# A change to a kernel

A Trainium2 kernel in raw Bass. Each change is traced through the code before it is run; then its result is given, and at the end why.

## The inputs

From the reference program:

~~~python
kernel_name = 'mk_xattn_ffn_d2_seqx_r4_8ca3ec'
~~~

The reference program's inputs, by name, type and shape:

~~~text
x: float32 [64, 128, 256]
ctx_1024: float32 [64, 128, 256]
L0_xattn_Wq: float32 [256, 256]
L0_xattn_bq: float32 [256]
L0_xattn_Wk: float32 [256, 256]
L0_xattn_bk: float32 [256]
L0_xattn_Wv: float32 [256, 256]
L0_xattn_bv: float32 [256]
L0_xattn_Wo: float32 [256, 256]
L0_xattn_bo: float32 [256]
L0_ffn_ln1_w: float32 [256]
L0_ffn_ln1_b: float32 [256]
L0_ffn_ln2_w: float32 [256]
L0_ffn_ln2_b: float32 [256]
L0_ffn_smha_sim: float32 [256, 8]
L0_ffn_smha_gates: float32 [8]
L0_ffn_q_proj: float32 [8, 256, 128]
L0_ffn_k_proj: float32 [8, 256, 128]
L0_ffn_v_proj: float32 [8, 256, 128]
L0_ffn_o_proj: float32 [8, 128, 256]
L0_ffn_moe_sim: float32 [256, 8]
L0_ffn_moe_gates: float32 [8]
L0_ffn_w1: float32 [8, 256, 256]
L0_ffn_w2: float32 [8, 256, 256]
L1_xattn_Wq: float32 [256, 256]
L1_xattn_bq: float32 [256]
L1_xattn_Wk: float32 [256, 256]
L1_xattn_bk: float32 [256]
L1_xattn_Wv: float32 [256, 256]
L1_xattn_bv: float32 [256]
L1_xattn_Wo: float32 [256, 256]
L1_xattn_bo: float32 [256]
L1_ffn_router_w: float32 [8, 256]
L1_ffn_router_b: float32 [8]
L1_ffn_expert_w: float32 [8, 256, 256]
L1_ffn_expert_b: float32 [8, 256]
~~~

## The kernel

This version passes the check below. Parts that the changes do not touch are left out, as marked.

~~~python
from collections import namedtuple
from contextlib import ExitStack
import numpy as np
import concourse.bass as bass
from concourse import mybir
F32 = mybir.dt.float32
F32R = mybir.dt.float32r
BF16 = mybir.dt.bfloat16
ALU = mybir.AluOpType
ACT = mybir.ActivationFunctionType
AX = mybir.AxisListType
P = 128
C = 256
KT = C // P
H = 16
# ... lines 16 to 18 left out
UH = 4
UNITS = H // UH
LN_EPS = 1e-5
HIDDEN = 1e30
CHUNK = 8
LARGEST = 3e38
class Named:
    pass
def named(**values):
    return namedtuple("named", values)(*values.values())
def wait(eng, sem, value):
    if isinstance(value, int) and value <= 0:
        return
    eng.wait_ge(sem, value)
def is_(index, value):
    return isinstance(index, int) and index == value
def mm3(pe, out, left, right, first, last):
    pe.matmul(out, left[0], right[0], start=first, stop=False)
    pe.matmul(out, left[1], right[0], start=False, stop=False)
    return pe.matmul(out, left[0], right[1], start=False, stop=last)
def clear(nc, sems):
    with nc.Block() as block:
        @block.sync
        def _(sp):
            for sem in sems:
                sp.sem_clear(sem)
# ... lines 45 to 50 stand in the diff
            bits = np.array([rest], np.float32).view(np.uint32) & np.uint32(0xFFFF0000)
            out.append(np.float64(bits.view(np.float32)[0]))
            rest = rest - out[-1]
        return out
    count_q, count_k = np.zeros((P, P)), np.zeros((P, P))
    for j in range(UNITS):
        half, quarter = k % 2 == j // 2, k % 4 == j
        more = 1.5 if j % 2 == j // 2 else 2.0
        for r, (mine, times) in enumerate(((half, 2.0), (quarter, more))):
# ... lines 60 to 70 stand in the diff
        "euler": np.full((P, 2, E), np.e),
    }
ROWS = [(f"{L}_xattn_{n}", C) for L in ("L0", "L1") for n in ("bv", "bo")] + [
    (f"L0_ffn_{n}", C) for n in ("ln1_w", "ln1_b", "ln2_w", "ln2_b")] + [
    ("L0_ffn_smha_gates", E), ("L0_ffn_moe_gates", E), ("L1_ffn_router_b", E)]
COLUMNS = [(f"{L}_xattn_{n}", 1) for L in ("L0", "L1") for n in ("bq", "bk")] + [
    ("L0_ffn_smha_sim", E), ("L0_ffn_moe_sim", E), ("L1_ffn_router_w", E)]
def layouts(a):
    on_partitions = lambda w: w.reshape(KT, P, -1).transpose(1, 0, 2).reshape(P, -1)
    def score_order(w):
        return w.reshape(-1, UNITS, 2, 2, D).transpose(0, 2, 1, 3, 4).reshape(w.shape)
    def value_order(w):
        return w.reshape(-1, 2, 2, UH, D).transpose(0, 2, 1, 3, 4).reshape(w.shape)
    def output_order(w):
        return w.reshape(KT, 2, UH, D, C).transpose(0, 2, 1, 3, 4).reshape(C, C)
    def attention_weights(wq, wk, wv, wo):
        return np.concatenate([on_partitions(w) for w in (score_order(wq), score_order(wk), value_order(wv),
                                                          output_order(wo))], 1)
    a = dict(a)
    for L in ("L0", "L1"):
        for n in ("bq", "bk"):
            a[f"{L}_xattn_{n}"] = score_order(a[f"{L}_xattn_{n}"])
        a[f"{L}_xattn_bv"] = value_order(a[f"{L}_xattn_bv"])
    n_seq = a["ctx_1024"].shape[0]
    ctx = a["ctx_1024"].reshape(n_seq // 2, 2, P, KT, P).transpose(0, 4, 3, 1, 2).reshape(n_seq // 2, P, KT * 2 * P)
    L0, L1 = ([a[f"{L}_xattn_{n}"] for n in ("Wq", "Wk", "Wv", "Wo")] for L in ("L0", "L1"))
    qkv = np.concatenate([a[f"L0_ffn_{n}_proj"] for n in "qkv"], 2)
    columns = {**a, "L1_ffn_router_w": a["L1_ffn_router_w"].T}
    expert_b = np.zeros((P, C), a["L1_ffn_expert_b"].dtype)
    expert_b[:E] = a["L1_ffn_expert_b"]
    return {
        "x": a["x"], "ctx": ctx,
        "constants": np.concatenate([c.reshape(P, -1).astype(np.float32) for c in constants().values()], 1),
        "rows": np.concatenate([a[n] for n, _ in ROWS]),
        "columns": np.concatenate([on_partitions(columns[n]) for n, _ in COLUMNS], 1),
        "expert_b": expert_b,
        "weights0": attention_weights(*(w.T for w in L0)),
        "weights1": np.concatenate([on_partitions(w) for w in qkv] + [w for w in a["L0_ffn_o_proj"]], 1),
        "weights2": np.concatenate([on_partitions(w) for n in ("w1", "w2") for w in a[f"L0_ffn_{n}"]], 1),
        "weights3": attention_weights(*L1),
        "weights4": np.concatenate([on_partitions(w.T) for w in a["L1_ffn_expert_w"]], 1),
    }
def prepare(nc, S, name, pieces=(), norms=0):
    hi_done = S.sem(f"{name}_hi")
    lo_done = S.sem(f"{name}_lo")
    step = S.sem(f"{name}_step")
    root = S.sem(f"{name}_root")
# ... lines 118 to 128 left out
        def _(act):
            def rounds(some):
                for _, (hi, _, src) in some:
                    act.activation(hi, src, ACT.Copy).then_inc(hi_done, 1)
            rounds(parts[0])
            if norms >= 1:
                act.wait_ge(step, FIRST_VAR)
                act.activation(S.root[:], S.var[:], ACT.Sqrt).then_inc(root, 1)
            rounds(parts[1])
            if norms >= 2:
                act.wait_ge(step, SECOND_VAR)
                act.activation(S.root[:], S.var[:], ACT.Sqrt).then_inc(root, 1)
            rounds(parts[2])
        @block.vector
        def _(dve):
            done = [0]
            def then(ins):
                done[0] += 1
                ins.then_inc(step, 1)
                dve.wait_ge(step, done[0])
            diff, var = S.rstd2, S.var
            if norms >= 1:
                then(dve.tensor_tensor(S.mean[:], even[:, :, 1], odd[:, :, 1], ALU.add))
                then(dve.tensor_tensor(diff[:], even[:, :, 1], odd[:, :, 1], ALU.subtract))
                then(dve.tensor_scalar(S.mean[:], S.mean[:], 0.5, None, ALU.mult))
                then(dve.tensor_tensor(diff[:], diff[:], diff[:], ALU.mult))
                then(dve.tensor_tensor(var[:], even[:, :, 2], odd[:, :, 2], ALU.add))
                then(dve.tensor_scalar(diff[:], diff[:], 0.25, LN_EPS, ALU.mult, ALU.add))
                then(dve.scalar_tensor_tensor(var[:], var[:], 1.0 / C, diff[:], ALU.mult, ALU.add))
            rests(dve, parts[0], False)
            if norms >= 1:
                dve.wait_ge(root, 1)
                then(dve.reciprocal(S.rstd[:], S.root[:]))
            if norms >= 2:
                then(dve.tensor_scalar(var[:], var[:], LN_EPS, None, ALU.subtract))
                then(dve.tensor_tensor(var[:], var[:], S.rstd[:], ALU.mult))
                then(dve.tensor_tensor(var[:], var[:], S.rstd[:], ALU.mult))
                then(dve.tensor_scalar(var[:], var[:], LN_EPS, None, ALU.add))
            rests(dve, parts[1], False)
            if norms >= 2:
                dve.wait_ge(root, 2)
                then(dve.reciprocal(S.rstd2[:], S.root[:]))
                then(dve.tensor_tensor(S.rstd2[:], S.rstd2[:], S.rstd[:], ALU.mult))
            rests(dve, parts[2], False)
        @block.gpsimd
        def _(pool):
            for some in parts:
                rests(pool, some, True)
# ... lines 177 to 179 left out
def attention(nc, S, L, ctx_dram, W, bias, counted, load_next):
    NP = S.n_seq // 2
    UP = 2 * UNITS
    with ExitStack() as mem:
        def sb(name, shape, dt=F32):
            return mem.enter_context(nc.sbuf_tensor(f"{L}_{name}", shape, dt))
        own_sems = []
        def sem(name):
            own_sems.append(mem.enter_context(nc.semaphore(f"{L}_{name}")))
            return own_sems[-1]
# ... lines 190 to 196 left out
        v_pad = sb("v_pad", [P, 2, 2, 2, 2 * UH, 32])
        probs = sb("probs", [P, 2, UH, P])
        probsT = sb("probsT", [P, 2, UH, P])
        neg_max = sb("neg_max", [P, UNITS, UH])
        sums, recip = sb("sums", [P, 2, KT, UH, 2]), sb("recip", [P, 2, KT, UH * 2])
        recip_wide = sb("recip_wide", [P, 2, KT, UH * 2 * D])
        o_raw, o_sb = sb("o_raw", [P, 2, 2, KT * P]), sb("o", [P, KT * P])
        oT = [sb("oT_hi", [P, 2, KT, P], F32R), sb("oT_lo", [P, 2, KT, P], F32R)]
        score_bank = [S.bank[u].rearrange("p (h k) -> p h k", h=UH) for u in range(UNITS)]
        pT_ps = S.bank[4].rearrange("p (h k) -> p h k", h=UH)
# ... lines 207 to 210 left out
        ctx_loaded = [sem("ctx_even_loaded"), sem("ctx_odd_loaded")]
        n_ready, bo_added, x_done = sem("n_ready"), sem("bo_added"), sem("x_done")
        tn_ready, nhi_ready, nlo_ready = sem("tn_ready"), sem("nhi_ready"), sem("nlo_ready")
        chi_ready, clo_ready = sem("chi_ready"), sem("clo_ready")
        q_made, k_made, v_made, y_made = sem("q_made"), sem("k_made"), sem("v_made"), sem("y_made")
        q_ready, kT_ready, v_ready, v_cleared = sem("q_ready"), sem("kT_ready"), sem("v_ready"), sem("v_cleared")
        halves_ready = sem("halves_ready")
        scores_ready, max_ready, exp_done = sem("scores_ready"), sem("max_ready"), sem("exp_done")
        pT_made, pT_ready, pv_done, o_kept = sem("pT_made"), sem("pT_ready"), sem("pv_done"), sem("o_kept")
        recip_done, recip_spread, recip_turned = sem("recip_done"), sem("recip_spread"), sem("recip_turned")
        o_done, o_ready, stats_done = sem("o_done"), sem("o_ready"), sem("stats_done")
        more = lambda p, ahead: not any(is_(p, NP - 1 - d) for d in range(ahead))
# ... lines 223 to 231 left out
        with nc.Block() as block:
            @block.sync
            def _(sp):
                def load(p, b):
                    wait(sp, clo_ready, p - 1)
                    sp.dma_start(ctx_in[:, b], ctx_dram[bass.ds(p, 1)].rearrange("n p c -> (n p) c")
                                 ).then_inc(ctx_loaded[b], 16)
                load(0, 0)
                load(1, 1)
                next_loaded = load_next(sp)
                if NP > 4:
                    with sp.Fori(1, NP // 2 - 1) as i:
                        for b in range(2):
                            load(2 * i + b, b)
                for b in range(2):
                    load(NP - 2 + b, b)
                wait(sp, *next_loaded)
            @block.tensor
            def _(pe):
                def turn_n(p):
                    wait(pe, n_ready, p + 1)
                    wait(pe, nlo_ready, p)
                    for k in range(KT):
                        for s in range(2):
                            last = pe.transpose(nT_ps[:, k, s * P:(s + 1) * P],
                                                normed[:, s, k * P:(k + 1) * P], S.ident[:])
# ... lines 258 to 272 left out
                                   [w[:, 2, k, :] for w in (W.hi, W.lo)], k == 0, k == KT - 1)
                    last.then_inc(v_made, 1)
                def project_q(p, m):
                    if m == 0:
                        pe.wait_ge(nlo_ready, p + 1)
                        pe.wait_ge(v_ready, p + 1)
                    for k in range(KT):
                        last = mm3(pe, turn_ps[:, m, :], [w[:, 0, k, m * P:(m + 1) * P] for w in (W.hi, W.lo)],
                                   [t[:, k, :] for t in nT], k == 0, k == KT - 1)
                    last.then_inc(q_made, 1)
                def project_o(p, s):
                    if s == 0:
                        pe.wait_ge(o_ready, 2 * p + 2)
                        if is_(p, NP - 1) or is_(p, NP - 2):
                            pe.wait_ge(q_ready, NP)
                            pe.wait_ge(kT_ready, NP)
                            wait(pe, x_done, p)
                        else:
                            pe.wait_ge(q_ready, p + 3)
                            if is_(p, NP - 3):
                                pe.wait_ge(kT_ready, NP)
                            else:
                                pe.wait_ge(kT_ready, p + 4)
                    for k in range(KT):
# ... lines 297 to 311 stand in the diff
                    if counted:
                        for u in range(UNITS):
                            at = slice(32 * u, 32 * u + 32)
                            pe.matmul(score_bank[u], S.count_q16[at, :],
                                      S.count_k16[at, :].unsqueeze(1).broadcast_to([32, UH, P]),
                                      start=False, stop=True, skip_group_check=True)
                    for i in range(UH):
                        m, e = divmod(i, 2)
                        for u in range(UNITS):
                            at = slice(32 * u, 32 * u + 32)
                            last = pe.matmul(score_bank[u][:, i, :], q_half[at, e, m, s * P:(s + 1) * P],
                                             kT[at, b, m, s * P:(s + 1) * P], start=False, stop=True,
                                             skip_group_check=True)
                    last.then_inc(scores_ready, 1)
                def turn_p(p, k):
                    wait(pe, exp_done, UP * p + k + 1)
                    wait(pe, pT_ready, UP * p + k)
                    if k == UP - 1:
                        if more(p, 2):
                            pe.wait_ge(nlo_ready, p + 3)
                    for i in range(UH):
                        last = pe.transpose(pT_ps[:, i, :], probs[:, k % 2, i, :], S.ident[:])
                    last.then_inc(pT_made, 1)
                def times_v(p, b, k):
                    s, u = divmod(k, UNITS)
                    m, e = divmod(u, 2)
                    wait(pe, pT_ready, UP * p + k + 1)
                    if u == 0:
                        wait(pe, o_kept, 2 * p + s - 1)
                    if k == 0:
                        pe.wait_ge(v_ready, p + 1)
                    for i in range(UH):
                        last = pe.matmul(o_ps[s][32 * i:32 * (i + 1), 0, m, :], v_pad[:, b, s, e, UH * m + i, :],
                                         probsT[:, k % 2, i, :], start=u == 0, stop=True, skip_group_check=True)
                    last.then_inc(pv_done, 1)
                def turn_recip(p, s):
                    pe.wait_ge(recip_spread, 2 * p + s + 1)
                    for m in range(KT):
                        last = pe.transpose(o_ps[s][:, 1, m, :], recip_wide[:, s, m, :], S.ident[:])
                    last.then_inc(recip_turned, 1)
                def step(p, b):
                    for s in range(2):
                        before = (p, b, 0) if s else (p - 1, 1 - b, 1)
                        score(p, b, s)
                        exists = s == 1 or not is_(p, 0)
                        if exists:
                            turn_p(before[0], UNITS * before[2] + UNITS - 1)
                        if s == 0 and more(p, 1):
                            project_v(p + 1, 1 - b, 0)
                        if s == 1 and more(p, 2):
# ... lines 362 to 372 stand in the diff
                                if s == 1 and more(p, 2):
                                    project_k(p + 2, b, 1)
                            else:
                                if s == 0 and more(p, 1):
                                    project_q(p + 1, u - 1)
                                if s == 1 and not is_(p, 0):
                                    project_o(p - 1, u - 1)
                            if s == 1 and u == 2 and more(p, 2):
# ... lines 381 to 386 stand in the diff
                for s in range(2):
                    project_v(0, 0, s)
                for m in range(KT):
                    project_q(0, m)
                pe.wait_ge(q_made, 2)
                turn_n(1)
                for m in range(KT):
                    project_k(1, 1, m)
                pairs(pe, step)
                turn_p(NP - 1, UP - 1)
                times_v(NP - 1, 1, UP - 1)
                turn_recip(NP - 1, 1)
                for s in range(2):
                    project_o(NP - 1, s)
            @block.scalar
            def _(act):
                def round_n(p):
                    act.wait_ge(tn_ready, p + 1)
                    wait(act, q_made, 2 * p)
                    act.activation(nT[0][:], nT_ps, ACT.Copy).then_inc(nhi_ready, 1)
                def round_c(p, b):
                    act.wait_ge(ctx_loaded[b], 8 * (p - b) + 16)
                    wait(act, v_made, 2 * (p - 1))
# ... lines 410 to 417 left out
                def exps(p, k):
                    s, u = divmod(k, UNITS)
# ... lines 420 to 423 left out
                    for i in range(UH):
                        last = act.activation(probs[:, k % 2, i, :], score_bank[u][:, i, :], ACT.Exp,
# ... lines 426 to 428 left out
                def keep_o(p, s):
                    n = 2 * p + s
                    act.wait_ge(pv_done, UP * p + (s + 1) * UNITS)
# ... lines 432 to 435 left out
                def step(p, b):
                    if more(p, 2):
                        round_c(p + 2, b)
                    for u in range(UNITS):
                        exps(p, u)
                    if not is_(p, 0):
                        keep_o(p - 1, 1)
                    if more(p, 1):
                        keep_q(p + 1)
                    for u in range(UNITS):
                        exps(p, UNITS + u)
                    keep_o(p, 0)
                    if more(p, 2):
# ... lines 449 to 457 left out
            def _(dve):
# ... lines 459 to 474 left out
                def keep_v(p, b):
                    dve.wait_ge(v_made, 2 * p + 2)
                    wait(dve, pv_done, UP * (p - 1))
                    for e in range(2):
                        half = slice(e * P, (e + 1) * P)
# ... lines 480 to 485 left out
                def row_max(p, k):
                    dve.wait_ge(scores_ready, 2 * p + k // UNITS + 1)
                    u = k % UNITS
                    dve.tensor_reduce(neg_max[:, u, :], score_bank[u], AX.X, ALU.min).then_inc(max_ready, 1)
# ... lines 490 to 493 left out
                def invert(p, s):
                    dve.wait_ge(exp_done, UP * p + (s + 1) * UNITS)
                    dve.reciprocal(recip[:, s], sums[:, s].rearrange("p m h e -> p m (h e)")).then_inc(recip_done, 1)
                def spread(p, s):
                    dve.wait_ge(recip_done, 2 * p + s + 1)
                    wait(dve, recip_turned, 2 * p + s - 1)
                    dve.tensor_copy(recip_wide[:, s].rearrange("p m (g d) -> p (m g) d", d=D),
                                    recip[:, s].rearrange("p m g -> p (m g)").unsqueeze(2).broadcast_to(
                                        [P, KT * 2 * UH, D])).then_inc(recip_spread, 1)
                def residual(p):
                    dve.wait_ge(y_made, 2 * p + 2)
                    dve.wait_ge(bo_added, p + 1)
                    two = S.x[:, bass.ds(2 * p, 2), :]
                    dve.tensor_tensor(two, token_ps, two, ALU.add).then_inc(x_done, 1)
                def stats(p):
                    dve.wait_ge(x_done, p + 1)
                    for s in range(2):
                        n = 2 * p + s
                        last = dve.bn_stats(S.stats[:, n, :], S.x[:, n, :])
                    last.then_inc(stats_done, 1)
                def step(p, b):
                    for s in range(2):
                        before = (p, 0) if s else (p - 1, 1)
                        exists = s == 1 or not is_(p, 0)
                        if exists:
                            invert(*before)
# ... lines 520 to 529 stand in the diff
                            keep_k(p + 2, b)
                        keep_p(p, UNITS * s + 1)
                        if s == 0 and more(p, 2):
                            norm(p + 2)
                        if s == 0 and not (is_(p, 0) or is_(p, 1)):
                            stats(p - 2)
                        keep_p(p, UNITS * s + 2)
                        if s == 1 and not is_(p, 0):
                            residual(p - 1)
                        if s == 1 and more(p, 2):
                            rest_n(p + 2)
                norm(0)
                dve.memset(v_pad[:], 0.0).then_inc(v_cleared, 1)
                rest_n(0)
                keep_k(0, 0)
                dve.wait_ge(v_cleared, 1)
                keep_v(0, 0)
                norm(1)
                rest_n(1)
                keep_k(1, 1)
                pairs(dve, step)
                invert(NP - 1, 1)
                keep_p(NP - 1, UP - 1)
                spread(NP - 1, 1)
# ... lines 554 to 556 left out
                dve.wait_ge(stats_done, NP)
            @block.gpsimd
            def _(pool):
# ... lines 560 to 563 left out
                def split_q(p):
# ... lines 565 to 567 left out
                    for e in range(2):
                        last = pool.tensor_tensor(q_half[:, e].rearrange("p k t -> p (k t)"), flat,
                                                  S.head_half[:, e:e + 1].broadcast_to([P, KT * 2 * P]), ALU.mult)
# ... lines 571 to 587 left out
                def step(p, b):
                    if more(p, 2):
                        rest_c(p + 2, b)
                    if not is_(p, 0):
                        normalize(p - 1, 0)
                    add_bo(p)
                    if not is_(p, 0):
                        normalize(p - 1, 1)
                    if more(p, 1):
# ... lines 597 to 604 left out
def gate_weights(nc, S, name, G):
    step, squares, root = (S.sem(f"{name}_{n}") for n in ("step", "squares", "root"))
    with nc.sbuf_tensor(f"{name}_ones", [P, P], F32) as ones, nc.Block() as block:
        @block.vector
        def _(dve):
            n = [0]
            def then(ins):
                n[0] += 1
                ins.then_inc(step, 1)
                dve.wait_ge(step, n[0])
            dve.memset(ones[:], 1.0)
            then(dve.tensor_tensor(G.work[:], G.sim[:], G.sim[:], ALU.mult))
            dve.wait_ge(squares, 1)
            then(dve.tensor_copy(G.norm[:], S.bank[0][:, 0:E]))
            then(dve.tensor_tensor(G.norm[:], S.bank[0][:, E:2 * E], G.norm[:], ALU.add))
            dve.wait_ge(root, 1)
            then(dve.tensor_scalar(G.norm[:], G.norm[:], 1e-12, None, ALU.max))
            then(dve.reciprocal(G.norm[:], G.norm[:]))
            then(dve.tensor_tensor(G.sim[:], G.sim[:], G.norm[:].unsqueeze(1).broadcast_to([P, KT, E]), ALU.mult))
            hi, lo = G.split[:, :, 0:E], G.split[:, :, E:2 * E]
            then(dve.tensor_copy(hi, G.sim[:]))
            then(dve.tensor_tensor(lo, G.sim[:], hi.bitcast(F32), ALU.subtract))
            dve.wait_ge(root, 2)
            then(dve.tensor_scalar(G.gates[:], G.gates[:], 1.0, None, ALU.add))
            then(dve.reciprocal(G.gates[:], G.gates[:]))
        @block.tensor
        def _(pe):
            pe.wait_ge(step, 1)
            pe.matmul(S.bank[0][:, 0:KT * E], ones[:], G.work[:].rearrange("p k e -> p (k e)"),
                      start=True, stop=True).then_inc(squares, 1)
        @block.scalar
        def _(act):
            act.wait_ge(step, 3)
            act.activation(G.norm[:], G.norm[:], ACT.Sqrt).then_inc(root, 1)
            act.activation(G.gates[:], G.gates[:], ACT.Exp, scale=-1.0).then_inc(root, 1)
# ... lines 640 to 650 left out
def gate_chain(dve, step, index, at):
    n = [at]
# ... lines 653 to 707 left out
def mixture_attention(nc, S, L, W, G, ln_w, ln_b, hs_dram, load_next):
    NS = S.n_seq
    Q3 = 3 * HID
    with ExitStack() as mem:
        def sb(name, shape, dt=F32):
            return mem.enter_context(nc.sbuf_tensor(f"{L}_{name}", shape, dt))
        own_sems = []
        def sem(name):
            own_sems.append(mem.enter_context(nc.semaphore(f"{L}_{name}")))
            return own_sems[-1]
# ... lines 718 to 742 left out
        names = ("n_made scaled n_ready squared guarded rooted tn_ready nhi_ready nlo_ready dots_made "
# ... lines 744 to 746 left out
                 "o_odd_added y_ready hs_ready x_added stats_done").split()
        M = named(**{n: sem(n) for n in names})
        hs_stored = [sem("hs_even_stored"), sem("hs_odd_stored")]
        has = lambda s, ahead: not any(is_(s, NS - 1 - d) for d in range(ahead))
        with nc.Block() as block:
            @block.sync
            def _(sp):
                next_loaded = load_next(sp)
                def step(s, b):
                    sp.wait_ge(M.hs_ready, s + 1)
                    sp.dma_start(hs_dram[bass.ds(s, 1)].rearrange("s t c -> (s t) c"), hs[:, b]
                                 ).then_inc(hs_stored[b], 16)
                parities(sp, NS, step)
                for b in range(2):
                    sp.wait_ge(hs_stored[b], 8 * NS)
                wait(sp, *next_loaded)
            @block.tensor
            def _(pe):
                def turn_n(s, b):
                    pe.wait_ge(M.n_ready, s + 1)
                    wait(pe, M.gate_step, GATE_STEPS * (s - 1) + 2)
                    for k in range(KT):
                        last = pe.transpose(nT_ps[:, k, :], normed[:, b, k * P:(k + 1) * P], S.ident[:])
# ... lines 770 to 783 left out
                def turn_qk(s, b):
                    pe.wait_ge(M.qkv_ready, s + 1)
                    wait(pe, M.alo_ready, s)
                    for n in range(2):
                        last = pe.transpose(qkT_ps[:, n, :], qkv[:, b, n * HID:(n + 1) * HID], S.ident[:])
# ... lines 789 to 793 left out
                def turn_p(s):
                    pe.wait_ge(M.exp_done, s + 1)
                    wait(pe, M.pT_ready, s)
                    pe.transpose(pT_ps, probs[:], S.ident[:]).then_inc(M.pT_made, 1)
# ... lines 798 to 800 left out
                def turn_a(s):
                    pe.wait_ge(M.attn_ready, s + 1)
                    pe.transpose(aT_ps, attn[:], S.ident[:]).then_inc(M.aT_made, 1)
# ... lines 804 to 813 left out
                def step(s, b):
                    first, one, two = is_(s, 0), has(s, 1), has(s, 2)
# ... lines 816 to 843 left out
            def _(act):
# ... lines 845 to 896 left out
                def step(s, b):
                    first, one, two = is_(s, 0), has(s, 1), has(s, 2)
# ... lines 899 to 929 left out
            def _(dve):
# ... lines 931 to 942 left out
                def gate_first(s):
                    dve.wait_ge(M.dots_made, s + 1)
                    dve.wait_ge(M.rooted, s + 1)
                    gate_before(S, dve, T, G, dots_ps.unsqueeze(1), M.gate_step, s)
# ... lines 947 to 969 left out
                def row_max(s):
# ... lines 971 to 973 left out
                    dve.tensor_tensor_reduce(masked[:], scores, S.hidden[:], 1.0, LARGEST, ALU.add, ALU.min, neg_max[:]
# ... lines 975 to 990 left out
                def weigh_out(s, b, n):
                    dve.wait_ge(M.o_even_made, 2 * s + n // 2 + 1)
                    for i in range(2):
                        at = 4 * s + n + i
# ... lines 995 to 998 left out
                        wait(dve, M.o_even_added, at)
                        dve.scalar_tensor_tensor(hs_even[:], o_bank[0][:, i, :], rw_out[:, b, 2 * n + i:2 * n + i + 1],
                                                 (hs_even if n or i else y)[:], ALU.mult, ALU.add).then_inc(M.o_even_added, 1)
                def finish(s, b):
# ... lines 1003 to 1008 left out
                    dve.bn_stats(seq_stats[:], hs[:, b, :]).then_inc(M.stats_done, 1)
                    dve.wait_ge(M.stats_done, s + 1)
                    dve.tensor_copy(S.stats[:, s, :], seq_stats[:])
                def step(s, b):
                    first, one, two, three = is_(s, 0), has(s, 1), has(s, 2), has(s, 3)
# ... lines 1014 to 1019 left out
                    if not (first or is_(s, 1)):
# ... lines 1021 to 1060 left out
            def _(pool):
# ... lines 1062 to 1082 left out
                def step(s, b):
                    first, one, two, three = is_(s, 0), has(s, 1), has(s, 2), has(s, 3)
                    if three:
                        affine(s + 3, 1 - b)
                    if not (first or is_(s, 1)):
# ... lines 1088 to 1113 left out
def mixture_mlp(nc, S, L, W, G, ln_w, ln_b, hs_dram, load_next):
    NS = S.n_seq
    NP = NS // 2
    with ExitStack() as mem:
        def sb(name, shape, dt=F32):
            return mem.enter_context(nc.sbuf_tensor(f"{L}_{name}", shape, dt))
        own_sems = []
        def sem(name):
            own_sems.append(mem.enter_context(nc.semaphore(f"{L}_{name}")))
            return own_sems[-1]
# ... lines 1124 to 1137 left out
        names = ("n_made scaled n_ready squared guarded rooted tn_ready nhi_ready nlo_ready dots_made gate_step gate_exp "
                 "gate_ready up_made inter_ready ihi_ready ilo_ready down_made added stats_done").split()
        M = named(**{n: sem(n) for n in names})
        hs_loaded = [sem("hs_even_loaded"), sem("hs_odd_loaded")]
        has = lambda p, ahead: not any(is_(p, NP - 1 - d) for d in range(ahead))
        with nc.Block() as block:
            @block.sync
            def _(sp):
                def step(p, b):
                    wait(sp, M.n_made, p - 1)
                    sp.dma_start(hs[:, b], hs_dram[bass.ds(2 * p, 2)].rearrange("s t c -> t s c")
                                 ).then_inc(hs_loaded[b], 16)
                for p in range(2):
                    step(p, p)
                next_loaded = load_next(sp)
                parities(sp, NP, step, begin=2)
                wait(sp, *next_loaded)
            @block.tensor
            def _(pe):
                def turn_n(p):
                    pe.wait_ge(M.n_ready, p + 1)
                    wait(pe, M.nlo_ready, p)
                    for k in range(KT):
                        for s in range(2):
                            last = pe.transpose(nT_ps[:, k, s * P:(s + 1) * P], normed[:, s, k * P:(k + 1) * P], S.ident[:])
# ... lines 1163 to 1189 left out
                def step(p, b):
                    for e in range(E):
# ... lines 1192 to 1194 left out
                        elif not is_(p, 0):
# ... lines 1196 to 1205 left out
            def _(act):
                def round_n(p, b):
                    act.wait_ge(M.tn_ready, p + 1)
                    wait(act, M.up_made, E * (p - 1))
                    act.activation(nT[0][:, b], nT_ps, ACT.Copy).then_inc(M.nhi_ready, 1)
                def squares(p):
                    act.wait_ge(M.n_ready, p + 1)
                    wait(act, M.guarded, p)
                    for s in range(2):
                        last = act.activation(square[:, s], normed[:, s, :], ACT.Square, accum_out=T.square_sum[:, s:s + 1])
                    last.then_inc(M.squared, 1)
                def gelu(p, e):
                    n = E * p + e
                    act.wait_ge(M.up_made, n + 1)
                    wait(act, M.ilo_ready, n - 1)
                    wait(act, M.down_made, n - 1)
                    act.activation(inter[:, e % 2], up_bank[e % 2], ACT.Gelu).then_inc(M.inter_ready, 1)
                    act.activation(iT[0][:, e % 2].rearrange("p k t -> p (k t)"), up_bank[e % 2], ACT.Gelu).then_inc(M.ihi_ready, 1)
                def step(p, b):
                    for e in range(E):
                        gelu(p, e)
                        if has(p, 1):
                            if e == 1:
                                round_n(p + 1, 1 - b)
                            if e == 2:
                                squares(p + 1)
                round_n(0, 0)
                squares(0)
                parities(act, NP, step)
            @block.vector
            def _(dve):
# ... lines 1237 to 1275 left out
                def finish(p, b):
                    dve.wait_ge(M.added, 2 * E * (p + 1))
                    for s in range(2):
                        dve.bn_stats(seq_stats[:, s, :], total[:, b, s, :]).then_inc(M.stats_done, 1)
                    dve.tensor_copy(S.x[:, bass.ds(2 * p, 2), :], total[:, b])
                    dve.wait_ge(M.stats_done, 2 * p + 2)
                    dve.tensor_copy(S.stats[:, bass.ds(2 * p, 2), :], seq_stats[:])
                def step(p, b):
                    for e in range(E):
# ... lines 1285 to 1287 left out
                        elif not is_(p, 0):
                            add(p - 1, 1 - b, E - 1)
                        if e == 1:
                            if not is_(p, 0):
# ... lines 1292 to 1313 left out
            def _(pool):
                def root(p):
                    pool.wait_ge(M.guarded, p + 1)
                    wait(pool, M.gate_step, GATE_STEPS * (p - 1) + 2)
                    pool.tensor_tensor(T.rnorm[:], T.squared[:], S.minus_half[:, 0:T.n], ALU.pow).then_inc(M.rooted, 1)
                def gate_exp(p):
                    pool.wait_ge(M.gate_step, GATE_STEPS * p + GATE_BEFORE)
                    pool.tensor_tensor(T.exp[:], S.euler[:], T.shifted[:], ALU.pow).then_inc(M.gate_exp, 1)
                def affine(p):
                    pool.wait_ge(M.n_made, p + 1)
                    wide = lambda t: t[:].unsqueeze(1).broadcast_to([P, 2, C])
                    pool.tensor_tensor(normed[:], normed[:], wide(ln_w), ALU.mult).then_inc(M.scaled, 1)
                    pool.wait_ge(M.scaled, p + 1)
                    pool.tensor_tensor(normed[:], normed[:], wide(ln_b), ALU.add).then_inc(M.n_ready, 1)
                def step(p, b):
                    if has(p, 1):
                        root(p + 1)
                        gate_exp(p + 1)
                    if has(p, 2):
                        affine(p + 2)
                affine(0)
                root(0)
                gate_exp(0)
                affine(1)
                parities(pool, NP, step)
        clear(nc, own_sems)
def routed_experts(nc, S, L, W, R, out_dram):
    NP = S.n_seq // 2
    SLOTS = E
    with ExitStack() as mem:
        def sb(name, shape, dt=F32):
            return mem.enter_context(nc.sbuf_tensor(f"{L}_{name}", shape, dt))
        own_sems = []
        def sem(name):
            own_sems.append(mem.enter_context(nc.semaphore(f"{L}_{name}")))
            return own_sems[-1]
# ... lines 1350 to 1365 left out
        M = named(**{n: sem(n) for n in names})
        stored = [sem("even_stored"), sem("odd_stored")]
        has = lambda p, ahead: not any(is_(p, NP - 1 - d) for d in range(ahead))
        STEPS = 9
        with nc.Block() as block:
            @block.sync
            def _(sp):
                def step(p, b):
                    sp.wait_ge(M.result_ready, 2 * p + 2)
                    sp.dma_start(out_dram[bass.ds(2 * p, 2)].rearrange("s t c -> t s c"), result[:, b]
                                 ).then_inc(stored[b], 16)
                parities(sp, NP, step)
                for b in range(2):
                    sp.wait_ge(stored[b], 8 * NP)
            @block.tensor
            def _(pe):
                def turn_n(p):
                    pe.wait_ge(M.n_ready, p + 1)
                    wait(pe, M.nlo_ready, p)
                    for k in range(KT):
                        for s in range(2):
                            last = pe.transpose(nT_ps[:, k, s * P:(s + 1) * P], normed[:, s, k * P:(k + 1) * P], S.ident[:])
# ... lines 1388 to 1395 left out
                def turn_gate(p, b):
                    pe.wait_ge(M.gate_ready, p + 1)
                    wait(pe, M.gT_ready, p)
                    for s in range(2):
                        last = pe.transpose(gateT_ps[:, s, :], gate[:, b, s, :], S.ident[:])
# ... lines 1401 to 1476 left out
            def _(dve):
# ... lines 1478 to 1487 left out
                wide = lambda t: t[:].unsqueeze(2).broadcast_to([P, 2, E])
                def chain(p, at):
                    n = [at]
# ... lines 1491 to 1495 left out
                def gate_first(p):
# ... lines 1497 to 1499 left out
                    tt(partial[:], dots_ps[:, :, E:2 * E], R.bias[:].unsqueeze(1).broadcast_to([P, 2, E]), ALU.add
# ... lines 1501 to 1545 left out
                def step(p, b):
                    for t in range(SLOTS):
                        if t % 2 == 0:
                            weigh(p, b, t)
                        if t == 1:
                            if not is_(p, 0):
# ... lines 1552 to 1573 left out
            @block.gpsimd
            def _(pool):
                def step(p, b):
                    for s in range(2):
                        q = 2 * p + s
                        for k in range(3):
                            pool.wait_ge(M.odd_read, 4 * q + k + 2)
                            wait(pool, M.odd_added, 3 * q + k)
                            pool.tensor_tensor(odd[:, s, :], odd[:, s, :], part[:, s, k, :], ALU.add).then_inc(M.odd_added, 1)
                parities(pool, NP, step)
        clear(nc, own_sems)
def setup(nc, S, a):
    loaded = S.sem("setup_loaded")
    S.x_loaded = [S.sem(f"x{n}_loaded") for n in range(S.n_seq // CHUNK)]
    with nc.Block() as block:
        @block.sync
        def _(sp):
            sp.dma_start(S.raw[:, 0:4 * KT * C], a["weights0"]).then_inc(loaded, 16)
            sp.dma_start(S.columns[:], a["columns"]).then_inc(loaded, 16)
            sp.dma_start(S.rows[:], a["rows"].partition_broadcast(P)).then_inc(loaded, 16)
            sp.dma_start(S.constants[:], a["constants"]).then_inc(loaded, 16)
            sp.dma_start(S.expert_b[:], a["expert_b"]).then_inc(loaded, 16)
            for n, chunk_loaded in enumerate(S.x_loaded):
                at = slice(n * CHUNK, (n + 1) * CHUNK)
# ... lines 1598 to 1604 stand in the diff
            for n, loaded in enumerate(S.x_loaded):
                dve.wait_ge(loaded, 16)
                for s in range(n * CHUNK, (n + 1) * CHUNK):
# ... lines 1608 to 1620 stand in the diff
            return mem.enter_context(nc.sbuf_tensor(name, shape, dt))
        S = Named()
        S.n_seq = a["x"].shape[0]
        S.sem = lambda name: mem.enter_context(nc.semaphore(name))
        S.bank = [mem.enter_context(nc.psum_tensor(f"bank{n}", [P, 512], F32))[:] for n in range(8)]
        S.x = sb("x_all", [P, S.n_seq, C])
        S.stats = sb("stats", [P, S.n_seq, 6])
        S.mean, S.var, S.root = (sb(n, [P, S.n_seq]) for n in ("mean", "var", "root"))
# ... lines 1629 to 1636 stand in the diff
            return [tile[:, int(e) - w:int(e)] for e, w in zip(ends, widths)]
        shapes = {n: c.shape[1:] for n, c in constants().items()}
        widths = [int(np.prod(s)) for s in shapes.values()]
# ... lines 1640 to 1646 stand in the diff
        S.columns = sb("columns", [P, KT * sum(w for _, w in COLUMNS)])
        column = dict(zip([n for n, _ in COLUMNS], parts(S.columns, [KT * w for _, w in COLUMNS])))
        by_expert = lambda name: column[name].rearrange("p (k e) -> p k e", k=KT)
        def gate(name):
            return named(sim=by_expert(f"{name}_sim"), work=sb(f"{name}_work", [P, KT, E]), norm=sb(f"{name}_norm", [P, E]),
                         split=sb(f"{name}_split", [P, KT, 2 * E], F32R)[:], gates=row[f"{name}_gates"])
        B = {L: named(q=column[f"{L}_bq"], k=column[f"{L}_bk"], v=row[f"{L}_bv"], o=row[f"{L}_bo"])
             for L in ("L0_xattn", "L1_xattn")}
        ln1, ln2 = ((row[f"L0_ffn_{n}_w"], row[f"L0_ffn_{n}_b"]) for n in ("ln1", "ln2"))
        attention_gate, mlp_gate = gate("L0_ffn_smha"), gate("L0_ffn_moe")
        R = named(raw=by_expert("L1_ffn_router_w"), split=sb("router_split", [P, KT, 2 * E], F32R)[:],
                  bias=row["L1_ffn_router_b"], expert_b=S.expert_b)
        hs_dram = nc.dram_tensor("hs", a["x"].shape, F32).ap()
        def weights(own, name, shape):
            return [own.enter_context(nc.sbuf_tensor(f"{name}_{part}", shape, F32R)) for part in ("hi", "lo")]
        weights_loaded = [S.sem(f"weights{n}_loaded") for n in range(5)]
        def load(n):
            def start(dma):
                source = a[f"weights{n}"]
                dma.dma_start(S.raw[:, 0:source.shape[1]], source).then_inc(weights_loaded[n], 16)
                return weights_loaded[n], 16
            return start
        setup(nc, S, a)
# ... lines 1670 to 1711 left out
def store(nc, S, out):
    stored = S.sem("out_stored")
    with nc.Block() as block:
        @block.sync
        def _(sp):
            sp.dma_start(out.rearrange("s t c -> t s c"), S.x[:]).then_inc(stored, 16)
            sp.wait_ge(stored, 16)
def kernel(**inputs):
# ... lines 1720 to 1723 left out
    for name, value in layouts({n: np.asarray(v) for n, v in inputs.items()}).items():
        value = np.ascontiguousarray(value)
# ... lines 1726 to 1730 left out
~~~

## The check

Each version is built for the chip and then run in the instruction-level simulator with its race detector on. The run must end, and the outputs must be finite and agree with the reference within bounds. A version can fail by a data race, a semaphore race, a deadlock, NaN or inf, wrong values, a read of memory that it has not written, or a refusal by the build. The simulator fills memory that was never written with NaN and refuses most reads of bytes that still belong to an earlier tile. The race detector takes semaphore waits and drains, with what follows from them, as order. Queue order serves between TensorE's matmuls and transposes, except in the row-tile case below; on another engine it does not order a compute instruction's write after an earlier compute instruction's read, whatever the distance. It also counts as data races, when nothing orders them, two engines on one PSUM bank and 32-partition quadrant, reads included; two matmuls from different row tiles of one tiling mode into one bank and quadrant; and two Pool instructions in which different Q7 cores both read or both write the same 16 partitions, the cores being counted from each operand's start partition. A wait on an engine's compute instruction covers its earlier compute instructions. Most reads of SBUF or PSUM bytes last written under another tensor's name are refused, padding included.

## Change 1, to the kernel above

~~~diff
--- before.py
+++ after.py
@@ -45,6 +45,11 @@
 def constants():
     k = np.arange(P)
     causal = k[:, None] <= k[None, :]
+    block, at = k % 32, np.arange(P)
+    hide_q = np.where(block[:, None] == at[None, :] // 4, 2.0 ** (126 - 70 * (at % 4))[None, :], 0.0)
+    inside = np.where(at % 4 > 0, 2.0 ** (70 * (at % 4) - 166), 0.0)
+    hide_k = np.where(block[:, None] == at[None, :] // 4, inside[None, :], 0.0)
+    hide_k = np.where(block[:, None] < at[None, :] // 4, 2.0 ** 126, hide_k)
     def thirds(v):
         out, rest = [], np.float64(v)
         for _ in range(3):
@@ -60,11 +65,16 @@
             for n, part in enumerate(thirds(-np.log(times))):
                 count_q[32 * j + 3 * r + n] = mine
                 count_k[32 * j + 3 * r + n] = mine * part
+    def packed(v):
+        bits = v.astype(np.float32).view(np.uint32) >> np.uint32(16)
+        return np.ascontiguousarray(bits.astype(np.uint16)).view(np.float32)
     return {
         "ident": np.eye(P),
         "hidden": np.where(causal.T, 0.0, HIDDEN),
-        "count_q": count_q,
-        "count_k": count_k,
+        "hide_q": packed(hide_q),
+        "hide_k": packed(hide_k),
+        "count_q": packed(count_q),
+        "count_k": packed(count_k),
         "head_half": (k[:, None] // D % 2 == np.arange(2)[None, :]) * -D ** -0.5,
         "rank": np.tile(np.arange(E, 0, -1), (P, 2, 1)),
         "minus_half": np.full((P, 2), -0.5),
@@ -297,15 +307,12 @@
                         last = mm3(pe, token_ps[:, s, :], [t[:, s, k, :] for t in oT],
                                    [w[:, 3, k, :] for w in (W.hi, W.lo)], k == 0, k == KT - 1)
                     last.then_inc(y_made, 1)
-                def hide(u):
-                    pe.matmul(score_bank[u], S.ident16[:], S.hidden16[:].unsqueeze(1).broadcast_to([P, UH, P]),
-                              start=True, stop=True)
                 def score(p, b, s):
                     wait(pe, exp_done, UP * p + UNITS * s)
-                    if is_(p, 0) and s == 0:
-                        for u in range(UNITS - 1):
-                            hide(u)
-                    hide(UNITS - 1)
+                    for u in range(UNITS):
+                        at = slice(32 * u, 32 * u + 32)
+                        pe.matmul(score_bank[u], S.hide_q16[at, :],
+                                  S.hide_k16[at, :].unsqueeze(1).broadcast_to([32, UH, P]), start=True, stop=True)
                     if s == 0:
                         pe.wait_ge(halves_ready, p + 1)
                         pe.wait_ge(kT_ready, p + 1)
@@ -362,11 +369,8 @@
                             project_k(p + 2, b, 0)
                         if exists:
                             times_v(before[0], before[1], UNITS * before[2] + UNITS - 1)
-                            turn_recip(before[0], before[2])
                         for u in range(UNITS - 1):
                             turn_p(p, UNITS * s + u)
-                            if s == 0 or more(p, 1):
-                                hide(u)
                             if u == 0:
                                 if s == 0 and more(p, 1):
                                     project_v(p + 1, 1 - b, 1)
@@ -381,6 +385,8 @@
                                 pe.wait_ge(pT_ready, UP * p + UNITS * s + u + 1)
                                 turn_n(p + 2)
                             times_v(p, b, UNITS * s + u)
+                            if u == 1 and exists:
+                                turn_recip(before[0], before[2])
                 turn_n(0)
                 for m in range(KT):
                     project_k(0, 0, m)
@@ -520,10 +526,11 @@
                         row_max(p, UNITS * s)
                         if exists:
                             keep_p(before[0], UNITS * before[1] + UNITS - 1)
-                            spread(*before)
                         for u in range(1, UNITS):
                             row_max(p, UNITS * s + u)
                         keep_p(p, UNITS * s)
+                        if exists:
+                            spread(*before)
                         if s == 0 and more(p, 1):
                             keep_v(p + 1, 1 - b)
                         if s == 1 and more(p, 2):
@@ -1598,7 +1605,7 @@
                 sp.dma_start(S.x[:, at, :], a["x"][at].rearrange("s t c -> t s c")).then_inc(chunk_loaded, 16)
             sp.wait_ge(loaded, 5 * 16)
 def first_stats(nc, S):
-    stats_done, mask_made = S.sem("first_stats_done"), S.sem("mask_made")
+    stats_done = S.sem("first_stats_done")
     with nc.Block() as block:
         @block.vector
         def _(dve):
@@ -1608,13 +1615,6 @@
                     last = dve.bn_stats(S.stats[:, s, :], S.x[:, s, :])
                 last.then_inc(stats_done, 1)
             dve.wait_ge(stats_done, len(S.x_loaded))
-        @block.gpsimd
-        def _(pool):
-            pool.tensor_copy(S.ident16[:], S.ident).then_inc(mask_made, 1)
-            pool.tensor_copy(S.hidden16[:], S.hidden).then_inc(mask_made, 1)
-            pool.tensor_copy(S.count_q16[:], S.count_q).then_inc(mask_made, 1)
-            pool.tensor_copy(S.count_k16[:], S.count_k).then_inc(mask_made, 1)
-            pool.wait_ge(mask_made, 4)
 def program(nc, a, out, phases=5):
     with ExitStack() as mem:
         def sb(name, shape, dt=F32):
@@ -1629,8 +1629,6 @@
         S.rstd, S.rstd2 = sb("rstd", [P, S.n_seq]), sb("rstd2", [P, S.n_seq])
         S.raw = sb("raw_weights", [P, 2 * E * KT * C])
         S.carrier = sb("carrier", [P, 2])
-        S.ident16, S.hidden16, S.count_q16, S.count_k16 = (
-            sb(n, [P, P], BF16) for n in ("ident16", "hidden16", "count_q16", "count_k16"))
         S.expert_b = sb("expert_bias", [P, C])
         def parts(tile, widths):
             ends = np.cumsum(widths)
@@ -1640,7 +1638,8 @@
         S.constants = sb("constants", [P, sum(widths)])
         c = dict(zip(shapes, parts(S.constants, widths)))
         S.ident, S.hidden, S.head_half, S.minus_half = c["ident"], c["hidden"], c["head_half"], c["minus_half"]
-        S.count_q, S.count_k = c["count_q"], c["count_k"]
+        S.hide_q16, S.hide_k16, S.count_q16, S.count_k16 = (
+            c[n].bitcast(BF16) for n in ("hide_q", "hide_k", "count_q", "count_k"))
         S.rank, S.euler = (c[n].rearrange("p (s e) -> p s e", e=E) for n in ("rank", "euler"))
         S.rows = sb("rows", [P, sum(w for _, w in ROWS)])
         row = dict(zip([n for n, _ in ROWS], parts(S.rows, [w for _, w in ROWS])))
~~~

### Trace

1. The hunks in order.
- `constants`: new 128×128 tables `hide_q`, `hide_k`.
- `packed` halves `hide_q`, `hide_k`, `count_q`, `count_k` to [128, 64] fp32 words, each holding two bf16 values.
- `hide(u)` goes. `score` now issues four K=32 matmuls with `start=True` into banks 0 to 3.
- PE `step`: `turn_recip` leaves its early place, and the in-loop `hide(u)` goes.
- PE `step`: `turn_recip(before)` follows `times_v` at `u == 1`. It touches `o_ps`, `recip_spread` and `recip_turned`.
- DVE `step`: `spread(*before)` moves behind `keep_p(p, UNITS * s)`.
- `first_stats`: `mask_made` and the Pool block go.
- The four BF16 tensors go. Their names become `bitcast(BF16)` views of `S.constants`.

2. Do `hide_q` and `hide_k` form the causal mask? The matmul gives out[q, k] = sum over rows r of hide_q[r, q] · hide_k[r, k]. Only the row with block = q // 4 is nonzero in `hide_q`, with value 2^(126 − 70a), where a = q % 4.
- For k // 4 < q // 4, `hide_k` is 0, so the key stays visible.
- For k // 4 > q // 4, `hide_k` is 2^126. The exponent is 252 − 70a, giving 2^252, 2^182, 2^112 and 2^42 for a = 0, 1, 2, 3.
- In the same block, with c = k % 4, c = 0 gives 0. Otherwise the exponent is −40 + 70(c − a).
- c = a gives 2^−40, negligible. c < a gives 2^−110 or less.
- c − a = 1, 2, 3 gives 2^30, 2^100 and 2^170.
The visible side is right. The hidden side holds 2^252, 2^182 and 2^170.

3. Are the operands themselves representable? `hide_q` takes 2^126, 2^56, 2^−14 and 2^−84. `inside` takes 2^−96, 2^−26 and 2^44. All are normal powers of two, so `bits >> 16` keeps them exactly. The values of `count_k` come from `thirds`, which masks with `0xFFFF0000`, and `count_q` holds only 0 and 1, so they are exact too. The little-endian `view(np.float32)` puts element 2j in the low half-word, which the BF16 view reads first. The operands survive packing intact.

4. Do the products fit the accumulator? The Trainium skill, TensorE: Matmul & The Clock Gate, gives accumulation as FP32 into PSUM. The fp32 maximum lies just under 2^128, about 3.4e38.
- q = 0, k = 4: a = 0, row 0 contributes 2^126 · 2^126 = 2^252, which is +inf in fp32.
- q = 0, k = 3: 2^126 · 2^44 = 2^170, also +inf.
- q = 1, k = 4: 2^56 · 2^126 = 2^182, again +inf.
The other 31 rows contribute 0 times a finite value, so no NaN arises in this sum. The old mask added the finite `HIDDEN = 1e30`. The first matmul of `score(0, 0, 0)` therefore writes inf into `score_bank[0]`, whatever the data and the schedule. Every later `score` repeats it in all four banks.

5. What happens to the inf downstream? The count and q·k matmuls run with `start=False` and add finite values, so the entries stay +inf. `row_max` reduces with `ALU.min`, and the diagonal entry is finite, so `neg_max` is finite. The rest of the arguments of the `ACT.Exp` call is in lines left out. If they negate the score, the input is −inf. The Trainium skill, ScalarE: Activation LUTs, says exp of −Inf returns 0, so the final outputs could be finite. The printed lines do show inf in PSUM, read by `tensor_reduce` and by the activation. That matches NaN or inf turning up on the way.

6. Are the new matmuls legal, and do the row tiles collide? `lhsT` and `rhs` both start at partition 32u, with K = 32, M = 128 and N = `UH` · 128 = 512, one bank each. Row tile u writes bank u only. The count and score matmuls behind it use the same `at` slice for the same bank. No bank is written by two row tiles of one mode. Each view starts at a whole fp32 column of `S.constants`, so bf16 alignment holds.

7. Are the banks free when the masks overwrite them? `score` begins with `wait(pe, exp_done, UP * p + UNITS * s)`.
- (p, s) = (0, 0) waits for 0 and is skipped. No exp has run in this block.
- (0, 1) waits for 4, (3, 0) for 24, and the last for 8(NP − 1) + 4.
Each value counts all four exps of the previous sequence. `row_max` also reads the banks. It reaches the exps through `max_ready`, and the wait on it sits in lines 420 to 423, which are left out. The ACT reads are closed by the `exp_done` wait.

8. Who writes the new views before their first read? The DMA `sp.dma_start(S.constants[:], a["constants"]).then_inc(loaded, 16)` writes them under the tensor's own name. `setup` ends with `sp.wait_ge(loaded, 5 * 16)`. The removed Pool block held only `pool.wait_ge(mask_made, 4)`, which guarded tensors that no longer exist. The printed code has no remaining use of `ident16` or `hidden16`. The constants tile gains 128 columns and loses 128, and four BF16 tiles are freed.

9. Can the moved `spread` and `turn_recip` close a cycle? Take step (0, s = 1), with before = (0, 0).
- PE reaches `turn_recip(0, 0)` after `times_v(0, 0, 5)` and waits for `recip_spread` ≥ 1.
- DVE runs `invert(0, 0)`, `row_max(0, 4)`, `keep_p(0, 3)`, `row_max(0, 5..7)`, `keep_p(0, 4)`, then `spread(0, 0)`.
- `times_v(0, 0, 5)` needs `pT_ready` ≥ 6, from `keep_p(0, 5)`. On DVE that follows `spread` and `keep_k(2, 0)`.
- `spread(0, 0)` waits for `recip_done` ≥ 1 and `recip_turned` ≥ −1, which is skipped.
- In general, `spread` n waits for `recip_turned` ≥ n − 1, the turn of two sequences back. PE issued that turn in an earlier half-step.
The tail keeps `spread(NP - 1, 1)` and `turn_recip(NP - 1, 1)`, so both counts end at 2·NP. No cycle runs through these waits.

10. Does the later `turn_recip` meet another engine in `o_ps`? It writes `o_ps[s][:, 1, m, :]`, beside the half that `times_v` writes. `keep_o` on ACT waits for `pv_done` on a printed line. Its read and any wait on `recip_turned` are in lines 432 to 435, which are left out. On ACT, `keep_o(p - 1, 1)` follows `exps(p, 3)`. `turn_recip(p - 1, 1)` on PE needs only `exps(p, 1)` behind it, so a wait there would not block PE. At s = 0, `project_o(p - 1, ·)` comes in the next half-step. At s = 1 it concerns pair p − 1, whose turns are already issued. A bank conflict here can be neither shown nor excluded from the printed lines.

11. Weighing. The overflow of step 4 is certain on every schedule and occurs at the first matmul of the first `score`. A conflict on `o_ps` is only possible, depends on unseen lines and would come later. Legality, first writes and wait counts closed in steps 6 to 9. The doubt is step 5, where the inf may vanish in the exp and leave finite, correct outputs. The forecast is that inf in the score banks is met first and fails the check.

Verdict before the run: it produces NaN or inf (chance of passing: 35 in 100).

### Result

The version produced NaN or inf.

~~~text
NonfiniteError: unnamed has 16000 nonfinite elements, 24.4140625%
~~~

## Trying a fix

Step 4 found it. Its overflowing products, 8 in each of 496 later block pairs plus 32 in-block, make 4000 per head, 16000 over `UH` heads: the message's 24.4140625% of one bank. A repair needs finite hidden exponents with negligible visible ones; only the table exponents set both.

~~~diff
--- before.py
+++ after.py
@@ -47,8 +47,8 @@
     causal = k[:, None] <= k[None, :]
     block, at = k % 32, np.arange(P)
-    hide_q = np.where(block[:, None] == at[None, :] // 4, 2.0 ** (126 - 70 * (at % 4))[None, :], 0.0)
-    inside = np.where(at % 4 > 0, 2.0 ** (70 * (at % 4) - 166), 0.0)
+    hide_q = np.where(block[:, None] == at[None, :] // 4, 2.0 ** (126 - 37 * (at % 4))[None, :], 0.0)
+    inside = np.where(at % 4 > 0, 2.0 ** (37 * (at % 4) - 149), 0.0)
     hide_k = np.where(block[:, None] == at[None, :] // 4, inside[None, :], 0.0)
-    hide_k = np.where(block[:, None] < at[None, :] // 4, 2.0 ** 126, hide_k)
+    hide_k = np.where(block[:, None] < at[None, :] // 4, 1.0, hide_k)
     def thirds(v):
         out, rest = [], np.float64(v)
~~~

Later blocks now give 2^126, 2^89, 2^52 and 2^15; hidden keys inside a block give 2^14, 2^51 and 2^88. All are finite. The diagonal gains at most 2^-23, and earlier keys less. The new risk is that 2^14 hides less than 1e30, though ordinary scores are far smaller. A conflict on `o_ps` from the moved `turn_recip` could still show, but likely does not. Chance of passing: 85 in 100.

The patched version passed the check.

The run confirms that the new exponents remove the nonfinite values; the patched version was not run on a chip. The patch cures the fault and keeps every scheduling change. It gives up margin: the weakest hidden product is 2^14, against `HIDDEN = 1e30` before the change, and the diagonal gains up to 2^-23 instead of 2^-40. "ordinary scores are far smaller" rests on inputs not printed; the pass supports it for the checked run.

## Why change 1 failed

The Trainium skill, TensorE: Matmul & The Clock Gate, gives accumulation as FP32, so each product of two table entries must stay below 2^128; the check refuses inf. Before the change, `S.ident16` selected single entries of `S.hidden16`, so every product was 0 or `HIDDEN` as a bf16 value, which is finite.

Harm on a chip is unsettled (not run). By the page that step 5 names, exp of −Inf is 0, but the rest of that call's arguments is left out.

The trace in hindsight. The forecast was right, and step 4 decided it.

Step 1 is false in "Their names become `bitcast(BF16)` views". Only `count_q16` and `count_k16` keep their names. `ident16` and `hidden16` vanish, and `hide_q16` and `hide_k16` are new. Step 8 is false in "The removed Pool block held only `pool.wait_ge(mask_made, 4)`". The block also held the four `pool.tensor_copy` instructions that filled the BF16 tensors; the DMA into `S.constants` now supplies the views instead.

The result settles the doubt of steps 5 and 11: the inf itself fails the check, whatever the exp would make of it.

Steps 5, 7 and 10 rested on left-out lines. Step 10 raised a possible `o_ps` conflict. The patched version keeps the same `turn_recip` and `spread` placement and passed, so the race detector found none there.

To carry over. When a mask is built as a matmul of two constant tables, compute the largest product of a left entry and a right entry on the same row. Its magnitude, and that of the sum over the rows, must stay below 2^128; that each factor is a valid bf16 does not ensure it.
